# A change to a kernel

A Trainium2 kernel in raw Bass. Each change is traced through the code before it is run; then its result is given, and at the end why.

## The inputs

The reference program's inputs, by name, type and shape:

~~~text
x: float32 [4096, 256]
adj: int32 [4096, 4096]
L0_gnn_W: float32 [4, 256, 64]
L0_gnn_a: float32 [4, 128]
L0_gnn_b: float32 [4, 64]
L1_gnn_W: float32 [256, 256]
L1_gnn_b: float32 [256]
L1_gnn_a: float32 [256, 1]
L2_gnn_W: float32 [256, 256]
L2_gnn_a: float32 [512, 1]
L2_gnn_wtrans: float32 [512, 256]
L3_gnn_W: float32 [4, 256, 64]
L3_gnn_a: float32 [4, 128, 1]
~~~

## The kernel

This version passes the check below. Parts that the changes do not touch are left out, as marked.

~~~python
import concourse.bass as bass
from concourse import mybir
from contextlib import ExitStack
f32 = mybir.dt.float32
f32r = mybir.dt.float32r
bf16 = mybir.dt.bfloat16
fp16 = mybir.dt.float16
i32 = mybir.dt.int32
ALU = mybir.AluOpType
ACT = mybir.ActivationFunctionType
AXX = mybir.AxisListType.X
P = 128
N = 4096
D = 256
H = 4
O = D // H
T = N // P
B = 512
NB = N // B
TB = B // P
CH = 8
NC = T // CH
G = 4
E1 = D + 1
E2 = D + 2
EH = O + 1
QB, QZ = 3, 2
EZ = (QB + QZ) * EH
ZSCALE = 128.0
SC = D + 2 * H
EPS = 1e-5
BIG = 2.0 ** 125
def program(nc, x, adj, W0, a0, b0, W1, b1, a1, W2, a2, wtrans, W3, a3, out):
    RMAX = bass.bass_isa.ReduceOp.max
    ctx = ExitStack()
    with ctx:
        def tensors(scope):
            return lambda name, shape, dt: scope.enter_context(nc.sbuf_tensor(name, shape, dt))
        held = []
        def sem(name):
            held.append(nc.alloc_semaphore(name))
            return held[-1]
# ... lines 43 to 45 left out
                def _(pool):
                    nc.clear_and_free_semaphores(held)
            held.clear()
        def at(tile, i):
            return tile[(slice(None), bass.ds(i, 1)) + (slice(None),) * (len(tile.shape) - 2)].squeeze(1)
        def linker(eng, counter):
            count = [0]
            def link(ins, base=None):
                count[0] += 1
                ins.then_inc(counter, 1)
                eng.wait_ge(counter, count[0] if base is None else base + count[0])
            return link, count
        maskT = nc.dram_tensor("maskT_scratch", [NB, P, T * B], bf16, kind="Internal").ap()
        rows = nc.dram_tensor("rows_scratch", [H, N], f32, kind="Internal").ap()
        proj = nc.dram_tensor("proj_scratch", [2, P, 2 * SC], f32, kind="Internal").ap()
        sb = tensors(ctx)
        x_sb = sb("x_sb", [P, T, D], f32)
        identb = sb("identb", [P, P], bf16)
        zerob = sb("zerob", [P, P], bf16)
        mone = sb("mone", [P, TB], f32)
        sd = sb("sd", [P, T, 2 * H], f32)
# ... lines 67 to 71 left out
        colsum = sb("colsum", [P, 2, T], f32)
        acc = [ctx.enter_context(nc.psum_tensor(f"acc{i}", [P, 512], f32)) for i in range(4)]
        tp = [ctx.enter_context(nc.psum_tensor(f"tp{i}", [P, 512], f32)) for i in range(2)]
        fo = [ctx.enter_context(nc.psum_tensor(f"fo{i}", [P, 512], f32)) for i in range(2)]
        def setup():
# ... lines 77 to 81 left out
            with ExitStack() as scope, nc.Block() as block:
# ... lines 83 to 87 left out
                tmp = sb("tmp_s", [P, H, O], f32)
                ones = sb("ones_s", [P, P], f32)
                ident = sb("ident_s", [P, P], f32)
                @block.sync
                def _(sp):
                    for i, W in ((0, W0), (1, W3)):
                        for k in range(2):
                            sp.dma_start(wcat[i][:, k, 0:D].rearrange("p (h o) -> p h o", h=H),
                                         W[:, k * P:(k + 1) * P, :].rearrange("h p o -> p h o")).then_inc(w_loaded, 16)
                    sp.dma_start(w2s[:, :, :], W2.rearrange("(k p) o -> p k o", k=2)).then_inc(w_loaded, 16)
                    sp.dma_start(av[0][:, :, :], a0.partition_broadcast(P)).then_inc(w_loaded, 16)
                    sp.dma_start(av[1][:, :, :], a3.rearrange("h e z -> h (e z)").partition_broadcast(P)).then_inc(w_loaded, 16)
                    sp.dma_start(a2s[:, :], a2.rearrange("e z -> (e z)").partition_broadcast(P)).then_inc(w_loaded, 16)
                    sp.wait_ge(setup_done, 24)
                    for i in range(2):
                        sp.dma_start(proj[i], wcat[i][:, :, :].rearrange("p k c -> p (k c)")).then_inc(proj_stored, 16)
                    sp.wait_ge(proj_stored, 32)
                @block.scalar
                def _(act):
                    act.dma_start(x_sb[:, :, :], x.rearrange("(t p) d -> p t d", p=P)).then_inc(x_loaded, 16)
                    act.wait_ge(x_loaded, 16)
                @block.gpsimd
                def _(pool):
                    nc.gpsimd.memset(zerob[:, :], 0.0)
                    nc.gpsimd.memset(mone[:, :], -1.0)
                    nc.gpsimd.memset(ones[:, :], 1.0).then_inc(const_ready, 1)
                    pool.wait_ge(const_ready, 1)
                    nc.gpsimd.affine_select(out=ident[:, :], in_=ones[:, :], compare_op=ALU.is_equal, fill=0.0,
                                            base=0, pattern=[[-1, P]], channel_multiplier=1).then_inc(const_ready, 1)
                    pool.wait_ge(const_ready, 2)
                    nc.gpsimd.tensor_copy(identb[:, :], ident[:, :])
                @block.vector
                def _(dve):
                    link, _ = linker(dve, setup_done)
                    dve.wait_ge(w_loaded, 16 * 8)
                    for i in range(2):
                        for k in range(2):
                            for q in range(2):
                                link(nc.vector.tensor_tensor(tmp[:, :, :], wcat[i][:, k, 0:D].rearrange("p (h o) -> p h o", h=H),
                                                             av[i][:, :, q * O:(q + 1) * O], ALU.mult))
                                link(nc.vector.reduce_sum(wcat[i][:, k, D + H * q:D + H * (q + 1)], tmp[:, :, :], AXX))
                    tmp2 = tmp[:, :, :].rearrange("p h o -> p (h o)")
                    for k in range(2):
# ... lines 131 to 215 stand in the diff
            id_ready = sem(f"id_ready{l}")
            var_ready = sem(f"var_ready{l}")
            rstd_ready = sem(f"rstd_ready{l}")
            norm_ready = sem(f"norm_ready{l}")
            h_ready = sem(f"h_ready{l}")
            tr_done = sem(f"tr_done{l}")
            ht_ready = sem(f"ht_ready{l}")
            feat_done = sem(f"feat_done{l}")
            fo_free = sem(f"fo_free{l}")
            th_in = sem(f"th_in{l}")
            th_ready = sem(f"th_ready{l}")
            th_used = sem(f"th_used{l}")
            dots_used = sem(f"dots_used{l}")
# ... lines 229 to 234 stand in the diff
                hbuf = sb(f"hbuf{l}", [P, G, D], f32)
                hT = sb(f"hT{l}", [P, G, 2, P], f32)
                st6 = sb(f"st6_{l}", [P, T, 6], f32)
                mean = sb(f"mean{l}", [P, T], f32)
                gap = sb(f"gap{l}", [P, T], f32)
                vare = sb(f"vare{l}", [P, T], f32)
                rstd = sb(f"rstd{l}", [P, T], f32)
                nmr = sb(f"nmr{l}", [P, T], f32)
                bias = sb(f"bias{l}", [P, D], f32) if l < 2 else None
                a1_bc = sb("a1_bc", [P, D], f32) if l == 1 else None
                thin = sb("thin", [P, G, D], f32) if l == 1 else None
                th = sb("th", [P, G, D], f32) if l == 1 else None
                dots = sb("dots", [P, G, D], f32) if l == 1 else None
                junk = sb("dots_copy", [P, G, D], f32) if l == 1 else None
                NW = {0: 2, 1: 3, 2: 0, 3: 1}[l]
                @block.sync
                def _(sp):
# ... lines 252 to 260 stand in the diff
                    if l == 1:
                        nc.vector.memset(keep["F"][:, :, D:E1], 1.0)
                    elif l == 2:
                        for q, value in ((0, 1.0), (1, 0.0)):
                            nc.vector.memset(keep["X"][:, :, q, D:D + 1].bitcast(f32), value)
                            nc.vector.memset(keep["X"][:, :, q, D + 1:E2].bitcast(f32), 0.0)
                    else:
                        nc.vector.memset(keep["F"][:, :, :, O:EH], 1.0)
                    with dve.Fori(0, T) as t:
                        nc.vector.bn_stats(at(st6, t), at(x_sb, t)).then_inc(stat, 1)
                    dve.wait_ge(stat, T)
                    link, _ = linker(dve, chain)
                    link(nc.vector.tensor_tensor(gap[:, :], st6[:, :, 1], st6[:, :, 4], ALU.subtract))
                    link(nc.vector.scalar_tensor_tensor(out=vare[:, :], in0=gap[:, :], scalar=0.25, in1=gap[:, :],
                                                        op0=ALU.mult, op1=ALU.mult))
                    link(nc.vector.tensor_tensor(gap[:, :], st6[:, :, 2], st6[:, :, 5], ALU.add))
                    link(nc.vector.scalar_tensor_tensor(out=vare[:, :], in0=gap[:, :], scalar=1.0 / D, in1=vare[:, :],
                                                        op0=ALU.mult, op1=ALU.add))
                    link(nc.vector.tensor_tensor(mean[:, :], st6[:, :, 1], st6[:, :, 4], ALU.add))
                    nc.vector.tensor_scalar(vare[:, :], vare[:, :], EPS, None, ALU.add).then_inc(var_ready, 1)
                    dve.wait_ge(rstd_ready, 1)
                    nc.vector.scalar_tensor_tensor(out=nmr[:, :], in0=mean[:, :], scalar=-0.5, in1=rstd[:, :],
# ... lines 283 to 382 stand in the diff
            all_ready = sem(f"all_ready{l}")
            sub_ready = sem(f"sub_ready{l}")
            exp_ready = sem(f"exp_ready{l}")
            rr_ready = sem(f"rr_ready{l}")
            rt_done = sem(f"rt_done{l}")
            rT_ready = sem(f"rT_ready{l}")
            mh_ready = sem(f"mh_ready{l}")
            mean_done = sem(f"mean_done{l}")
            rows_stored = sem(f"rows_stored{l}")
            w_loaded = sem(f"wm_loaded{l}")
            bv_ready = sem(f"bv_ready{l}")
            zf_ready = sem(f"zf_ready{l}")
# ... lines 395 to 400 left out
            with ExitStack() as scope, nc.Block() as block:
                sb = tensors(scope)
                ident = sb(f"identm{l}", [P, P], f32)
                ones = sb(f"ones{l}", [P, P], f32)
                wr = sb(f"wm{l}", [P, 2, SC], f32)
# ... lines 406 to 412 left out
                if l != 2:
# ... lines 414 to 417 left out
                    Zh = Z[:, :, :, :].bitcast(fp16)
                @block.vector
                def _(dve):
                    link, count = linker(dve, chain)
                    nc.vector.tensor_copy(ident[:, :], identb[:, :])
                    nc.vector.memset(ones[:, :], 1.0)
                    if l == 2:
                        link(nc.vector.tensor_scalar(sd[:, :, 2:3], sd[:, :, 1:2], -1.0, None, ALU.mult))
                        nc.vector.reduce_max(red[:, 0:2], sd[:, :, 1:3].rearrange("p t h -> p h t"), AXX).then_inc(red_ready, 1)
                    else:
                        nc.vector.reduce_max(red[:, :], sd[:, :, H:2 * H].rearrange("p t h -> p h t"), AXX).then_inc(red_ready, 1)
                    link(nc.vector.reduce_sum(mh[:, :], colsum[:, :, :], AXX))
                    for k in range(2):
                        nc.vector.tensor_scalar(mhb[:, k, :], ones[:, :], mh[:, k:k + 1], 1.0 / N,
                                                ALU.mult, ALU.mult).then_inc(mh_ready, 1)
                    dve.wait_ge(all_ready, 1)
                    if l == 2:
                        nc.vector.tensor_tensor(dsh[:, :, 0:2], sd[:, :, 1:3],
                                                allred[:, 0:2].unsqueeze(1).to_broadcast([P, T, 2]), ALU.subtract).then_inc(sub_ready, 1)
# ... lines 437 to 439 left out
                    else:
                        nc.vector.tensor_tensor(dsh[:, :, :], sd[:, :, H:2 * H],
                                                allred[:, :].unsqueeze(1).to_broadcast([P, T, H]), ALU.subtract).then_inc(sub_ready, 1)
# ... lines 443 to 446 left out
                    nc.vector.tensor_copy(rT[0:NR, :], tp[0][0:NR, 0:P]).then_inc(rT_ready, 1)
                    if l != 2:
                        dve.wait_ge(exp_ready, 1)
                        nc.vector.tensor_tensor(bv[:, :, :], bco[:, :, :], vco[:, :, :], ALU.mult).then_inc(bv_ready, 1)
                        dve.wait_ge(bv_ready, 1)
                        nc.vector.tensor_scalar(vco[:, :, :], vco[:, :, :], ZSCALE, None, ALU.mult).then_inc(bv_ready, 1)
# ... lines 453 to 459 left out
                    else:
                        nc.vector.memset(meanbc[:, :, O:EH], 1.0)
                        nc.vector.tensor_copy(meanbc[:, :, 0:O], fo[0][:, 0:D].rearrange("p (h o) -> p h o", h=H))
                        dve.sem_inc(zf_free, G)
                        with dve.Fori(0, T // G) as t0:
                            for p in range(G):
# ... lines 466 to 469 left out
                                nc.vector.tensor_tensor(rest[:, p, :, :], bf[:, p, :, :], at(Z, t)[:, :, 0:EH],
                                                        ALU.subtract).then_inc(rest_ready, 1)
                            for p in range(G):
                                t = t0 * G + p
                                dve.wait_ge(second, t + 1)
                                nc.vector.tensor_tensor(at(Z, t)[:, :, 2 * EH:3 * EH], rest[:, p, :, :], at(Z, t)[:, :, EH:2 * EH],
                                                        ALU.subtract).then_inc(zf_free, 1)
                @block.gpsimd
                def _(pool):
                    pool.wait_ge(red_ready, 1)
                    nc.gpsimd.partition_all_reduce(allred[:, 0:n], red[:, 0:n], P, RMAX).then_inc(all_ready, 1)
                    if l != 2:
                        pool.wait_ge(bv_ready, 2)
                        with pool.Fori(0, T // G) as t0:
                            for p in range(G):
                                t = t0 * G + p
                                pool.wait_ge(zf_free, t + 1)
                                pool.sem_inc(bv_ready, 1)
                                nc.gpsimd.tensor_tensor(zf[:, p, :, :], at(F, t), at(vco, t).unsqueeze(2).to_broadcast([P, H, EH]), ALU.mult)
                                nc.gpsimd.tensor_tensor(bf[:, p, :, :], at(F, t), at(bv, t).unsqueeze(2).to_broadcast([P, H, EH]),
                                                        ALU.mult).then_inc(zf_ready, 1)
                @block.scalar
                def _(act):
                    act.wait_ge(sub_ready, 2)
                    if l == 2:
                        nc.scalar.activation(rr[:, 0:2, :], ssh[:, 0:2, :], ACT.Exp, scale=-0.8).then_inc(rr_ready, 1)
                        nc.scalar.activation(bco[:, :, 0:2], dsh[:, :, 0:2], ACT.Exp, scale=0.8)
                        nc.scalar.activation(vco[:, :, 0:2], dsh[:, :, 0:2], ACT.Exp, scale=0.2)
                    else:
                        nc.scalar.activation(rr[:, :, :], ssh[:, :, :], ACT.Exp, scale=-0.8).then_inc(rr_ready, 1)
                        nc.scalar.activation(bco[:, :, :], dsh[:, :, :], ACT.Exp, scale=0.8)
                        nc.scalar.activation(vco[:, :, :], dsh[:, :, :], ACT.Exp, scale=0.2).then_inc(exp_ready, 1)
                        with act.Fori(0, T // G) as t0:
                            for p in range(G):
                                t = t0 * G + p
                                act.wait_ge(zf_ready, t + 1)
                                nc.scalar.activation(at(Zh, t)[:, :, QB * EH:(QB + 1) * EH], zf[:, p, :, :], ACT.Copy).then_inc(first, 1)
                                nc.scalar.activation(at(Z, t)[:, :, 0:EH], bf[:, p, :, :], ACT.Copy).then_inc(first, 1)
                            for p in range(G):
                                t = t0 * G + p
                                act.wait_ge(rest_ready, t + 1)
                                nc.scalar.activation(at(Z, t)[:, :, EH:2 * EH], rest[:, p, :, :], ACT.Copy).then_inc(second, 1)
                @block.tensor
                def _(pe):
                    pe.wait_ge(mh_ready, 2)
                    if l != 2:
                        pe.wait_ge(w_loaded, 16)
                    for k in range(2):
                        if l == 2:
                            last = nc.tensor.matmul(fo[0][:, k * P:(k + 1) * P], mhb[:, k, :], ident[:, :], start=True, stop=True)
                        else:
                            last = nc.tensor.matmul(fo[0][:, 0:D], mhb[:, k, :], wr[:, k, 0:D], start=(k == 0), stop=(k == 1))
                    last.then_inc(mean_done, 1)
                    pe.wait_ge(rr_ready, 1)
                    nc.tensor.transpose(tp[0][0:NR, 0:P], rr[:, :, :].rearrange("p h t -> p (h t)")[:, 0:NR], ident[:, :]).then_inc(rt_done, 1)
                @block.sync
                def _(sp):
                    if l != 2:
                        sp.dma_start(wr[:, :, :].rearrange("p k c -> p (k c)"), proj[0 if l == 0 else 1]).then_inc(w_loaded, 16)
                    sp.wait_ge(rT_ready, 1)
                    sp.dma_start(rows.rearrange("h (t p) -> (h t) p", p=P)[0:NR, :], rT[0:NR, :]).then_inc(rows_stored, 16)
                    sp.wait_ge(rows_stored, 16)
        def gat(l, Z):
# ... lines 533 to 545 left out
            sp_step = sem(f"sp_step{l}")
            flag_turn = sem(f"flag_turn{l}")
            with ExitStack() as scope, nc.Block() as block:
                sb = tensors(scope)
                mask = sb(f"mask{l}", [P, T, B], bf16)
# ... lines 551 to 590 left out
                def _(act):
                    act.sem_inc(acc_free, TB)
                    def step(n, h, jp, slot):
                        act.wait_ge(used, n + 1)
                        for q in range(2):
                            last = nc.scalar.activation(cut[:, slot, 0, q, :], rbc[:, h % 2, :], ACT.Sigmoid,
                                                        bias=bco[:, bass.ds(jp * 2 + q, 1), h:h + 1].squeeze(1), scale=-BIG)
# ... lines 598 to 715 left out
                def _(dve):
                    nc.vector.reduce_max(red[:, :], e[:, 0, :], AXX).then_inc(red_ready, 1)
                    dve.wait_ge(all_ready, 1)
                    nc.vector.tensor_scalar(w[:, :], e[:, 0, :], allred[:, :], None, ALU.subtract).then_inc(sub_ready, 1)
                    dve.wait_ge(exp_ready, 1)
                    nc.vector.scalar_tensor_tensor(out=w[:, :], in0=e[:, 1, :], scalar=0.0, in1=w[:, :],
                                                   op0=ALU.not_equal, op1=ALU.mult).then_inc(w_ready, 1)
                    nc.vector.memset(Z1[:, :, :, E1:E2].bitcast(f32), 0.0)
                    with dve.Fori(0, T // G) as t0:
                        for p in range(G):
                            t = t0 * G + p
                            dve.wait_ge(hi_ready, t + 1)
                            nc.vector.scalar_tensor_tensor(out=Z1[:, bass.ds(t, 1), 1, 0:E1].squeeze(1), in0=at(F, t),
                                                           scalar=w[:, bass.ds(t, 1)],
                                                           in1=Z1[:, bass.ds(t, 1), 0, 0:E1].squeeze(1).bitcast(f32),
                                                           op0=ALU.mult, op1=ALU.subtract)
                @block.gpsimd
                def _(pool):
                    pool.wait_ge(red_ready, 1)
                    nc.gpsimd.partition_all_reduce(allred[:, :], red[:, :], P, RMAX).then_inc(all_ready, 1)
                @block.scalar
                def _(act):
                    act.wait_ge(sub_ready, 1)
                    nc.scalar.activation(w[:, :], w[:, :], ACT.Exp).then_inc(exp_ready, 1)
                    act.wait_ge(w_ready, 1)
                    with act.Fori(0, T // G) as t0:
                        for p in range(G):
                            t = t0 * G + p
                            nc.scalar.activation(Z1[:, bass.ds(t, 1), 0, 0:E1].squeeze(1), at(F, t), ACT.Copy,
                                                 scale=w[:, bass.ds(t, 1)]).then_inc(hi_ready, 1)
# ... lines 746 to 763 left out
                def _(sp):
                    def load_mask(b, c):
                        sp.dma_start(mask[:, c * CH:(c + 1) * CH, :], maskd[bass.ds(b, 1), :, c * CH:(c + 1) * CH, :].squeeze(0)
                                     ).then_inc(mask_loaded[c], 16)
                    for c in range(NC):
                        load_mask(0, c)
                    with sp.Fori(0, NB - 1) as b:
                        for c in range(NC):
                            sp.wait_ge(wide_ready, b * T + (c + 1) * CH)
                            sp.sem_inc(sp_step, 1)
                            load_mask(b + 1, c)
                @block.scalar
                def _(act):
                    with act.Fori(0, NB) as b:
                        for c in range(NC):
                            act.wait_ge(mask_loaded[c], 16 * b + 16)
                            act.sem_inc(act_step, 1)
                            with act.Fori(0, CH // R) as it:
                                for k in range(R):
                                    t = it * R + c * CH + k
                                    act.wait_ge(wide_used, b * T + t + 1)
                                    nc.scalar.activation(wide[:, k, :], at(mask, t), ACT.Copy).then_inc(wide_ready, 1)
# ... lines 786 to 840 left out
        def signed_attention(X):
# ... lines 842 to 863 left out
            with ExitStack() as scope, nc.Block() as block:
# ... lines 865 to 948 left out
                def _(act):
                    act.sem_inc(acc_free, TB)
                    def highs(u, s, t0, count):
                        with act.Fori(0, count // R) as it:
                            for k in range(R):
# ... lines 954 to 956 left out
                                nc.scalar.activation(Ghi[:, k, :], fac[:, k, :], ACT.Copy,
                                                     scale=vco[:, bass.ds(t, 1), s:s + 1].squeeze(1)).then_inc(hi_ready, 1)
# ... lines 959 to 991 left out
                def _(pe):
                    pe.sem_inc(used, R)
# ... lines 994 to 1001 left out
                    def products(u, t0, count):
                        with pe.Fori(0, count // R) as it:
                            for k in range(R):
                                t = it * R + t0 + k
                                for w, q in ((Ghi, 0), (Ghi, 1), (Glo, 0)):
# ... lines 1007 to 1010 left out
                                    for i in range(TB):
                                        last = nc.tensor.matmul(acc[i][:, 0:E2], w[:, k, i * P:(i + 1) * P],
                                                                X[:, bass.ds(t, 1), q, :].squeeze(1),
                                                                start=False, stop=False, skip_group_check=True)
                                last.then_inc(used, 1)
                    def closed():
                        for i in range(TB):
                            last = edge(i, False)
                        last.then_inc(acc_ready, 1)
                    def project(b):
                        pe.wait_ge(norm_ready, 2 * b + 2)
                        for i in range(TB + 1):
                            if i < TB:
                                for s in range(2):
                                    for k in range(2):
                                        last = nc.tensor.transpose(tp[i % 2][:, (s * 2 + k) * P:(s * 2 + k + 1) * P],
                                                                   e[:, s, i, k * P:(k + 1) * P], ident[:, :])
                                last.then_inc(turned, 1)
                            if i > 0:
                                pe.wait_ge(t_ready, b * TB + i)
                                p = (i - 1) % 2
                                for k in range(4):
                                    last = nc.tensor.matmul(fo[p][:, 0:D], eT[:, p, k, :], wt[:, k, :], start=(k == 0), stop=(k == 3))
                                last.then_inc(y_ready, 1)
# ... lines 1035 to 1050 left out
                def _(pool):
                    pool.sem_inc(elu_free, 2)
                    K = 5
                    def normalise(u, s):
# ... lines 1055 to 1057 left out
                        pool.sem_inc(flag_turn, 1)
# ... lines 1059 to 1062 left out
                        link(nc.gpsimd.tensor_tensor(es, es, fm[:, :, :], ALU.add), u * K)
                        link(nc.gpsimd.tensor_tensor(rc[:, :], es[:, :, D], mone[:, :], ALU.pow), u * K)
                        nc.gpsimd.tensor_tensor(es[:, :, 0:D], es[:, :, 0:D], rc[:, :].unsqueeze(2).to_broadcast([P, TB, D]),
                                                ALU.mult).then_inc(norm_ready, 1)
                        pool.wait_ge(norm_ready, u + 1)
                        pool.sem_inc(chain, 1)
                    def add(b):
                        for i in range(TB):
                            n = b * TB + i
                            pool.wait_ge(neg_ready, n + 1)
                            nc.gpsimd.tensor_tensor(neg[:, i % 2, :], neg[:, i % 2, :], mone[:, 0:1].to_broadcast([P, D]), ALU.add).then_inc(add_step, 1)
                            pool.wait_ge(add_step, 3 * n + 1)
                            nc.gpsimd.tensor_tensor(pos[:, i % 2, :], pos[:, i % 2, :], neg[:, i % 2, :], ALU.add).then_inc(add_step, 1)
                            pool.wait_ge(add_step, 3 * n + 2)
                            xs = x_sb[:, bass.ds(n, 1), :].squeeze(1)
                            nc.gpsimd.tensor_tensor(xs, xs, pos[:, i % 2, :], ALU.add).then_inc(add_step, 1)
                            pool.wait_ge(add_step, 3 * n + 3)
                            pool.sem_inc(elu_free, 1)
                    normalise(0, 0)
                    normalise(1, 1)
                    with pool.Fori(0, NB - 1) as b:
                        add(b)
                        normalise(b * 2 + 2, 0)
                        normalise(b * 2 + 3, 1)
                    add(NB - 1)
        def layer2():
            with ExitStack() as scope:
                X = tensors(scope)("X2", [P, T, 2, E2], f32r)
                features(2, None, 2, {"X": X})
                factors(2)
                signed_attention(X)
        def store_x():
            stored = sem("stored")
            with nc.Block() as block:
                @block.sync
                def _(sp):
                    sp.dma_start(out.rearrange("(t p) d -> p t d", p=P), x_sb[:, :, :]).then_inc(stored, 16)
                    sp.wait_ge(stored, 16)
        def gat_layer(l, bias):
            with ExitStack() as scope:
                Z = tensors(scope)(f"Z{l}", [P, T, H, EZ], bf16)
                with ExitStack() as inner:
                    F = tensors(inner)(f"F{l}", [P, T, H, EH], f32)
                    def load_w(sp, wr, b_, _, loaded):
# ... lines 1107 to 1117 stand in the diff
        clear_semaphores()
        layer2()
        clear_semaphores()
        gat_layer(3, None)
        store_x()
_INS = ["x", "adj", "L0_gnn_W", "L0_gnn_a", "L0_gnn_b", "L1_gnn_W", "L1_gnn_b", "L1_gnn_a",
        "L2_gnn_W", "L2_gnn_a", "L2_gnn_wtrans", "L3_gnn_W", "L3_gnn_a"]
def kernel(**inputs):
    import numpy as _np
    import concourse.bacc as _bacc
    from concourse import mybir as _mybir
    from concourse.bass_utils import run_bass_kernel_spmd as _run
# ... lines 1130 to 1135 left out
    args.append(nc.dram_tensor("out_x", (N, D), f32, kind="ExternalOutput").ap())
# ... lines 1137 to 1139 left out
~~~

## The check

Each version is built for the chip and then run in the instruction-level simulator with its race detector on. The run must end, and the outputs must be finite and agree with the reference within bounds. A version can fail by a data race, a semaphore race, a deadlock, NaN or inf, wrong values, a read of memory that it has not written, or a refusal by the build. The simulator fills memory that was never written with NaN and refuses most reads of bytes that still belong to an earlier tile.

## Change 1, to the kernel above

~~~diff
--- before.py
+++ after.py
@@ -131,85 +131,66 @@
                         for q in range(2):
                             link(nc.vector.tensor_tensor(tmp2, w2s[:, k, :], a2s[:, q * D:(q + 1) * D], ALU.mult))
                             link(nc.vector.reduce_sum(wa2[:, k, q:q + 1], tmp2, AXX))
-        def build_mask():
-            adj_loaded = [sem(f"adj_loaded{s}") for s in range(2)]
-            cast_done = sem("cast_done")
-            turned = sem("turned")
-            copied = sem("copied")
-            stored = [sem(f"mask_stored{s}") for s in range(2)]
-            half_free = sem("half_free")
-            sp_step = sem("sp_step_mask")
-            adj_t = adj.rearrange("(t p) j -> t p j", p=P)
-            slots = [tp[0], tp[1], fo[0], fo[1]]
-            with ExitStack() as scope, nc.Block() as block:
+        class MaskBuild:
+            def __init__(self, scope, stage):
                 sb = tensors(scope)
-                adj_sb = sb("adj_sb", [P, 2, N], i32)
-                adj16 = sb("adj16", [P, NC, CH * P], bf16)
-                stage = sb("stage", [P, 2, T, B], bf16)
-                def row_tiles(eng, body, after=None):
-                    with eng.Fori(0, NB // 2) as pair:
-                        for s in range(2):
-                            b = pair * 2 + s
-                            for it in range(TB):
-                                body(b * TB + it, b, s, it)
-                            if after:
-                                after(b, s)
-                @block.sync
-                def _(sp):
-                    def load(t, b, s, it):
-                        sp.wait_ge(cast_done, NC * t + NC)
-                        sp.sem_inc(sp_step, 1)
-                        sp.dma_start(adj_sb[:, it % 2, :], adj_t[bass.ds(t, 1)].squeeze(0)).then_inc(adj_loaded[it % 2], 16)
-                    row_tiles(sp, load)
-                @block.scalar
-                def _(act):
-                    act.sem_inc(cast_done, 2 * NC)
-                    def cast(t, b, s, it):
-                        act.wait_ge(adj_loaded[it % 2], 8 * (b * TB + it - it % 2) + 16)
-                        for c in range(NC):
-                            act.wait_ge(turned, t * NC + c + 1)
-                            nc.scalar.activation(adj16[:, c, :], adj_sb[:, it % 2, c * CH * P:(c + 1) * CH * P],
-                                                 ACT.Relu).then_inc(cast_done, 1)
-                    row_tiles(act, cast)
-                @block.tensor
-                def _(pe):
-                    pe.sem_inc(turned, NC)
-                    def turn(t, b, s, it):
-                        for c in range(NC):
-                            pe.wait_ge(cast_done, t * NC + c + 1 + 2 * NC)
-                            pe.wait_ge(copied, t * NC + c + 1)
-                            for q in range(CH):
-                                last = nc.tensor.transpose(slots[c][:, :].bitcast(bf16)[:, q * P:(q + 1) * P],
-                                                           adj16[:, c, q * P:(q + 1) * P], identb[:, :])
-                            last.then_inc(turned, 1)
-                    row_tiles(pe, turn)
-                @block.vector
-                def _(dve):
-                    dve.sem_inc(copied, NC)
-                    def copy(t, b, s, it):
-                        if it == 0:
-                            dve.wait_ge(half_free, b + 1)
-                        for c in range(NC):
-                            dve.wait_ge(turned, t * NC + c + 1 + NC)
-                            nc.vector.tensor_scalar(stage[:, s, c * CH:(c + 1) * CH, it * P:(it + 1) * P],
-                                                    slots[c][:, :].bitcast(bf16).rearrange("p (q i) -> p q i", q=CH),
-                                                    0.0, None, ALU.is_gt).then_inc(copied, 1)
-                    row_tiles(dve, copy)
-                @block.gpsimd
-                def _(pool):
-                    pool.sem_inc(half_free, 2)
-                    with pool.Fori(0, NB // 2) as pair:
-                        for s in range(2):
-                            b = pair * 2 + s
-                            pool.wait_ge(copied, (b * TB + TB) * NC + NC)
-                            pool.sem_inc(sp_step, 1)
-                            pool.dma_start(maskT[bass.ds(b, 1)].squeeze(0), stage[:, s, :, :].rearrange("p t i -> p (t i)")
-                                           ).then_inc(stored[s], 16)
-                            pool.wait_ge(stored[s], 16 * pair + 16)
-                            pool.sem_inc(half_free, 1)
-        def features(l, load_w, n, keep):
-            tps = [tp[0], tp[1], acc[0], acc[1]]
-            fos = [fo[0], fo[1], acc[2], acc[3]]
+                self.stage = stage
+                self.adj_sb = sb("adj_sb", [P, 2, N], i32)
+                self.adj16 = sb("adj16", [P, NC, CH * P], bf16)
+                self.slots = [tp[0], tp[1]]
+                self.adj_loaded = [sem(f"adj_loaded{s}") for s in range(2)]
+                self.cast_done = sem("cast_done")
+                self.turned = sem("turned")
+                self.copied = sem("copied")
+                self.half_free = sem("half_free")
+                self.stored = [sem(f"mask_stored{s}") for s in range(2)]
+                self.sp_step = sem("sp_step_mask")
+            def load(self, sp):
+                adj_t = adj.rearrange("(t p) j -> t p j", p=P)
+                with sp.Fori(0, T // 2) as pair:
+                    for p in range(2):
+                        t = pair * 2 + p
+                        sp.wait_ge(self.cast_done, NC * t + NC)
+                        sp.sem_inc(self.sp_step, 1)
+                        sp.dma_start(self.adj_sb[:, p, :], adj_t[bass.ds(t, 1)].squeeze(0)).then_inc(self.adj_loaded[p], 16)
+            def cast(self, act, b, s):
+                for it in range(TB):
+                    t = b * TB + it
+                    act.wait_ge(self.adj_loaded[it % 2], 8 * (t - it % 2) + 16)
+                    for c in range(NC):
+                        act.wait_ge(self.turned, t * NC + c + 1)
+                        nc.scalar.activation(self.adj16[:, c, :], self.adj_sb[:, it % 2, c * CH * P:(c + 1) * CH * P],
+                                             ACT.Relu).then_inc(self.cast_done, 1)
+            def turn(self, pe, b, s):
+                for it in range(TB):
+                    t = b * TB + it
+                    for c in range(NC):
+                        pe.wait_ge(self.cast_done, t * NC + c + 1 + 2 * NC)
+                        pe.wait_ge(self.copied, t * NC + c + 1)
+                        for q in range(CH):
+                            last = nc.tensor.transpose(self.slots[c % 2][:, :].bitcast(bf16)[:, q * P:(q + 1) * P],
+                                                       self.adj16[:, c, q * P:(q + 1) * P], identb[:, :])
+                        last.then_inc(self.turned, 1)
+            def copy(self, dve, b, s):
+                for it in range(TB):
+                    t = b * TB + it
+                    if it == 0:
+                        dve.wait_ge(self.half_free, b + 1)
+                    for c in range(NC):
+                        dve.wait_ge(self.turned, t * NC + c + 1 + NC)
+                        nc.vector.tensor_scalar(self.stage[:, s, c * CH:(c + 1) * CH, it * P:(it + 1) * P],
+                                                self.slots[c % 2][:, :].bitcast(bf16).rearrange("p (q i) -> p q i", q=CH),
+                                                0.0, None, ALU.is_gt).then_inc(self.copied, 1)
+            def store(self, pool, b, s):
+                pool.wait_ge(self.copied, (b * TB + TB) * NC + 2)
+                pool.sem_inc(self.sp_step, 1)
+                pool.dma_start(maskT[bass.ds(b, 1)].squeeze(0), self.stage[:, s, :, :].rearrange("p t i -> p (t i)")
+                               ).then_inc(self.stored[s], 16)
+                pool.wait_ge(self.stored[s], 8 * (b - s) + 16)
+                pool.sem_inc(self.half_free, 1)
+        def features(l, load_w, n, keep, stage=None):
+            tps = [fo[p // 2][:, p % 2 * D:(p % 2 + 1) * D] for p in range(G)]
+            fos = acc
             stat = sem(f"stat{l}")
             chain = sem(f"norm_chain{l}")
             w_loaded = sem(f"wr_loaded{l}")
@@ -229,6 +210,7 @@
             x_biased = sem(f"x_biased{l}")
             with ExitStack() as scope, nc.Block() as block:
                 sb = tensors(scope)
+                mask = MaskBuild(scope, stage) if stage is not None else None
                 wr = sb(f"wr{l}", [P, 2, n], f32) if l != 2 else wa2
                 ident = sb(f"ident{l}", [P, P], f32)
                 mhalf = sb(f"mhalf{l}", [P, T], f32)
@@ -252,9 +234,13 @@
                     if NW:
                         load_w(sp, wr, bias, a1_bc, w_loaded)
                         sp.wait_ge(w_loaded, 16 * NW)
+                    if mask:
+                        mask.load(sp)
                 @block.vector
                 def _(dve):
                     dve.sem_inc(fo_free, G)
+                    if mask:
+                        dve.sem_inc(mask.copied, 2)
                     if l == 1:
                         dve.sem_inc(th_used, G)
                     nc.vector.tensor_copy(ident[:, :], identb[:, :]).then_inc(id_ready, 1)
@@ -283,100 +269,122 @@
                                                    op0=ALU.mult, op1=ALU.mult).then_inc(norm_ready, 1)
                     if NW:
                         dve.wait_ge(w_loaded, 16 * NW)
-                    with dve.Fori(0, T // G) as t0:
-                        for p in range(G):
-                            t = t0 * G + p
-                            dve.wait_ge(feat_done, t + G + 1)
-                            if l == 1:
-                                dve.wait_ge(th_used, t + 1)
-                                nc.vector.tensor_tensor(thin[:, p, :], fos[p][:, 0:D], bias[:, :], ALU.add).then_inc(th_in, 1)
-                                nc.vector.tensor_copy(at(keep["F"], t)[:, 0:D], fos[p][:, 0:D]).then_inc(fo_free, 1)
-                            elif l == 2:
-                                hi = keep["X"][:, bass.ds(t, 1), 0, 0:D].squeeze(1)
-                                nc.vector.tensor_copy(hi, hbuf[:, p, :]).then_inc(th_in, 1)
-                                nc.vector.tensor_copy(at(sd, t)[:, 0:2], fos[p][:, 0:2])
-                                dve.wait_ge(th_in, t + 1)
-                                nc.vector.tensor_tensor(keep["X"][:, bass.ds(t, 1), 1, 0:D].squeeze(1), hbuf[:, p, :],
-                                                        hi.bitcast(f32), ALU.subtract).then_inc(fo_free, 1)
-                            else:
-                                nc.vector.tensor_copy(at(keep["F"], t)[:, :, 0:O], fos[p][:, 0:D].rearrange("p (h o) -> p h o", h=H))
-                                nc.vector.tensor_copy(at(sd, t), fos[p][:, D:SC]).then_inc(fo_free, 1)
-                        if l == 1:
+                    with dve.Fori(0, T // G // 2) as pair:
+                        for s in range(2):
+                            t0 = pair * 2 + s
                             for p in range(G):
                                 t = t0 * G + p
-                                dve.wait_ge(th_ready, t + 1)
-                                dve.wait_ge(dots_used, t + 1)
-                                nc.vector.tensor_tensor(dots[:, p, :], th[:, p, :], a1_bc[:, :], ALU.mult).then_inc(th_used, 1)
+                                dve.wait_ge(feat_done, t + G + 1)
+                                if l == 1:
+                                    dve.wait_ge(th_used, t + 1)
+                                    nc.vector.tensor_tensor(thin[:, p, :], fos[p][:, 0:D], bias[:, :], ALU.add).then_inc(th_in, 1)
+                                    nc.vector.tensor_copy(at(keep["F"], t)[:, 0:D], fos[p][:, 0:D]).then_inc(fo_free, 1)
+                                elif l == 2:
+                                    hi = keep["X"][:, bass.ds(t, 1), 0, 0:D].squeeze(1)
+                                    nc.vector.tensor_copy(hi, hbuf[:, p, :]).then_inc(th_in, 1)
+                                    nc.vector.tensor_copy(at(sd, t)[:, 0:2], fos[p][:, 0:2])
+                                    dve.wait_ge(th_in, t + 1)
+                                    nc.vector.tensor_tensor(keep["X"][:, bass.ds(t, 1), 1, 0:D].squeeze(1), hbuf[:, p, :],
+                                                            hi.bitcast(f32), ALU.subtract).then_inc(fo_free, 1)
+                                else:
+                                    nc.vector.tensor_copy(at(keep["F"], t)[:, :, 0:O], fos[p][:, 0:D].rearrange("p (h o) -> p h o", h=H))
+                                    nc.vector.tensor_copy(at(sd, t), fos[p][:, D:SC]).then_inc(fo_free, 1)
+                            if l == 1:
+                                for p in range(G):
+                                    t = t0 * G + p
+                                    dve.wait_ge(th_ready, t + 1)
+                                    dve.wait_ge(dots_used, t + 1)
+                                    nc.vector.tensor_tensor(dots[:, p, :], th[:, p, :], a1_bc[:, :], ALU.mult).then_inc(th_used, 1)
+                            if mask:
+                                mask.copy(dve, t0, s)
                 @block.gpsimd
                 def _(pool):
                     nc.gpsimd.memset(mhalf[:, :], -0.5).then_inc(x_biased, 1)
                     pool.wait_ge(x_biased, 1)
                     pool.wait_ge(var_ready, 1)
                     nc.gpsimd.tensor_tensor(rstd[:, :], vare[:, :], mhalf[:, :], ALU.pow).then_inc(rstd_ready, 1)
-                    if l == 0:
+                    if mask:
+                        pool.sem_inc(mask.half_free, 2)
                         pool.wait_ge(w_loaded, 16 * NW)
-                        with pool.Fori(0, T) as t:
-                            pool.wait_ge(h_ready, t + 1)
-                            pool.sem_inc(x_biased, 1)
-                            nc.gpsimd.tensor_tensor(at(x_sb, t), at(x_sb, t), bias[:, :], ALU.add)
+                        with pool.Fori(0, T // G // 2) as pair:
+                            for s in range(2):
+                                t0 = pair * 2 + s
+                                for p in range(G):
+                                    t = t0 * G + p
+                                    pool.wait_ge(h_ready, t + 1)
+                                    pool.sem_inc(x_biased, 1)
+                                    nc.gpsimd.tensor_tensor(at(x_sb, t), at(x_sb, t), bias[:, :], ALU.add)
+                                mask.store(pool, t0, s)
                 @block.scalar
                 def _(act):
                     act.sem_inc(ht_ready, G)
+                    if mask:
+                        act.sem_inc(mask.cast_done, 2 * NC)
                     if l == 1:
                         act.sem_inc(dots_used, G)
                     act.wait_ge(norm_ready, 1)
-                    with act.Fori(0, T // G) as t0:
-                        for p in range(G):
-                            t = t0 * G + p
-                            act.wait_ge(tr_done, t + 1)
-                            if l == 2:
-                                act.wait_ge(fo_free, t + 1)
-                            nc.scalar.activation(hbuf[:, p, :], at(x_sb, t), ACT.Relu, bias=nmr[:, bass.ds(t, 1)],
-                                                 scale=rstd[:, bass.ds(t, 1)]).then_inc(h_ready, 1)
-                        for p in range(G):
-                            t = t0 * G + p
-                            act.wait_ge(tr_done, t + G + 1)
-                            act.wait_ge(feat_done, t + 1)
-                            for k in range(2):
-                                last = nc.scalar.activation(hT[:, p, k, :], tps[p][:, k * P:(k + 1) * P], ACT.Copy,
-                                                            accum_out=colsum[:, k, bass.ds(t, 1)])
-                            last.then_inc(ht_ready, 1)
-                        if l == 1:
+                    with act.Fori(0, T // G // 2) as pair:
+                        for s in range(2):
+                            t0 = pair * 2 + s
                             for p in range(G):
                                 t = t0 * G + p
-                                act.wait_ge(th_in, t + 1)
-                                act.wait_ge(th_used, t + 1)
-                                nc.scalar.activation(th[:, p, :], thin[:, p, :], ACT.Tanh,
-                                                     accum_out=keep["e"][:, 1, bass.ds(t, 1)]).then_inc(th_ready, 1)
+                                act.wait_ge(tr_done, t + 1)
+                                if l == 2:
+                                    act.wait_ge(fo_free, t + 1)
+                                nc.scalar.activation(hbuf[:, p, :], at(x_sb, t), ACT.Relu, bias=nmr[:, bass.ds(t, 1)],
+                                                     scale=rstd[:, bass.ds(t, 1)]).then_inc(h_ready, 1)
                             for p in range(G):
                                 t = t0 * G + p
-                                act.wait_ge(th_used, t + G + 1)
-                                nc.scalar.activation(junk[:, p, :], dots[:, p, :], ACT.Copy,
-                                                     accum_out=keep["e"][:, 0, bass.ds(t, 1)]).then_inc(dots_used, 1)
+                                act.wait_ge(tr_done, t + G + 1)
+                                act.wait_ge(feat_done, t + 1)
+                                for k in range(2):
+                                    last = nc.scalar.activation(hT[:, p, k, :], tps[p][:, k * P:(k + 1) * P], ACT.Copy,
+                                                                accum_out=colsum[:, k, bass.ds(t, 1)])
+                                last.then_inc(ht_ready, 1)
+                            if l == 1:
+                                for p in range(G):
+                                    t = t0 * G + p
+                                    act.wait_ge(th_in, t + 1)
+                                    act.wait_ge(th_used, t + 1)
+                                    nc.scalar.activation(th[:, p, :], thin[:, p, :], ACT.Tanh,
+                                                         accum_out=keep["e"][:, 1, bass.ds(t, 1)]).then_inc(th_ready, 1)
+                                for p in range(G):
+                                    t = t0 * G + p
+                                    act.wait_ge(th_used, t + G + 1)
+                                    nc.scalar.activation(junk[:, p, :], dots[:, p, :], ACT.Copy,
+                                                         accum_out=keep["e"][:, 0, bass.ds(t, 1)]).then_inc(dots_used, 1)
+                            if mask:
+                                mask.cast(act, t0, s)
                 @block.tensor
                 def _(pe):
                     pe.sem_inc(tr_done, G)
+                    if mask:
+                        pe.sem_inc(mask.turned, NC)
                     pe.sem_inc(feat_done, G)
                     pe.wait_ge(id_ready, 1)
                     if NW:
                         pe.wait_ge(w_loaded, 16 * NW)
-                    with pe.Fori(0, T // G) as t0:
-                        for p in range(G):
-                            t = t0 * G + p
-                            pe.wait_ge(h_ready, t + 1)
-                            pe.wait_ge(ht_ready, t + 1)
-                            for k in range(2):
-                                last = nc.tensor.transpose(tps[p][:, k * P:(k + 1) * P],
-                                                           hbuf[:, p, k * P:(k + 1) * P], ident[:, :])
-                            last.then_inc(tr_done, 1)
-                        for p in range(G):
-                            t = t0 * G + p
-                            pe.wait_ge(ht_ready, t + G + 1)
-                            pe.wait_ge(fo_free, t + 1)
-                            for k in range(2):
-                                last = nc.tensor.matmul(fos[p][:, 0:n], hT[:, p, k, :], wr[:, k, 0:n],
-                                                        start=(k == 0), stop=(k == 1))
-                            last.then_inc(feat_done, 1)
+                    with pe.Fori(0, T // G // 2) as pair:
+                        for s in range(2):
+                            t0 = pair * 2 + s
+                            for p in range(G):
+                                t = t0 * G + p
+                                pe.wait_ge(h_ready, t + 1)
+                                pe.wait_ge(ht_ready, t + 1)
+                                for k in range(2):
+                                    last = nc.tensor.transpose(tps[p][:, k * P:(k + 1) * P],
+                                                               hbuf[:, p, k * P:(k + 1) * P], ident[:, :])
+                                last.then_inc(tr_done, 1)
+                            for p in range(G):
+                                t = t0 * G + p
+                                pe.wait_ge(ht_ready, t + G + 1)
+                                pe.wait_ge(fo_free, t + 1)
+                                for k in range(2):
+                                    last = nc.tensor.matmul(fos[p][:, 0:n], hT[:, p, k, :], wr[:, k, 0:n],
+                                                            start=(k == 0), stop=(k == 1))
+                                last.then_inc(feat_done, 1)
+                            if mask:
+                                mask.turn(pe, t0, s)
         def factors(l, F=None, Z=None):
             chain = sem(f"chain{l}")
             red_ready = sem(f"red_ready{l}")
@@ -1107,11 +1115,11 @@
                         sp.dma_start(wr[:, :, :].rearrange("p k c -> p (k c)"), proj[0 if l == 0 else 1]).then_inc(loaded, 16)
                         if bias is not None:
                             sp.dma_start(b_[:, :], bias.rearrange("h o -> (h o)").partition_broadcast(P)).then_inc(loaded, 16)
-                    features(l, load_w, SC, {"F": F})
+                    stage = Z[:, :, :, :].rearrange("p t h e -> p (t h e)")[:, 0:2 * T * B].rearrange("p (s t i) -> p s t i", s=2, t=T)
+                    features(l, load_w, SC, {"F": F}, stage if l == 0 else None)
                     factors(l, F, Z)
                 gat(l, Z)
         setup()
-        build_mask()
         gat_layer(0, b0)
         clear_semaphores()
         layer1()
~~~

### Trace

1. Hunks in order.
- `build_mask` becomes class `MaskBuild`. `slots` shrinks from four banks to tp0 and tp1, `stage` is passed in, and `copied` credits drop from NC to 2.
- In `features`, `tps` becomes 256-column halves of fo0 and fo1, and `fos` becomes acc0..acc3.
- A `mask` object is made, adding adj_sb and adj16 to the scope.
- SP gains `mask.load`. DVE gains 2 credits on `copied`.
- The DVE, Pool, ACT and PE loops become 4 pairs of s, with copy, store, cast and turn appended.
- `gat_layer` views Z as `stage`, and `build_mask()` is removed.

2. Constants: T=32, G=4, TB=4, NB=8, NC=4, CH=8. `T // G // 2` is 4, so t0 runs 0..7 and serves as b. Tile t = 4*t0+p covers 0..31, and b*TB+it covers the same range.

3. Do the slot counts follow the halving? Number the turns n = 4t+c; the slot is c%2 = n%2. `wait_ge(self.copied, t * NC + c + 1)` starts from 2 credits. n=0 and n=1 pass at once. n=2 needs 3, which is copy 0. n=127 needs 128, which is copies 0..125, so slot n-2 has been read. Each turn writes 8*128 bf16 = 2048 bytes, one bank.

4. adj16 has four slots. Cast n waits `turned` n+1 over 4 credits: n=4 needs 5, turn 0; n=127 needs 128, turn 123. Turn n waits cast_done n+9 over 8 credits, which is cast n. Copy n waits turned n+5, which is turn n. All three are exact.

5. adj_sb: load t waits 4t+4 over 8 credits. t=2 needs 12, the four casts of tile 0; t=31 needs 128, the casts through tile 29. Cast waits 8*(t-it%2)+16: t=0 gives 16, t=1 gives 16 on the other semaphore, t=2 gives 32, t=31 gives 256, the sixteenth load of slot 1. A later load of one slot starts only after the earlier one was consumed, so its DMA increments do not mix.

6. Stage: copy at b waits half_free b+1 over 2 credits. b=2 needs 3, store 0; b=7 needs 8, store 5. Store waits copied 16b+18, all sixteen copies of b plus 2 credits. Its DMA wait is 8*(b-s)+16: b=0 gives 16, b=2 gives 32, b=7 with s=1 gives 64, the fourth store of that half. Pool waits out every store, so none outlives the block.

7. Can interleaving deadlock? In group 0, ACT issues four Relus, the four hT pairs, then casts. Cast 4 needs turn 0. PE reaches turn 0 after its matmuls, whose ht_ready has been supplied and whose fo_free has G credits. Turn 2 needs copy 0; DVE reaches it after feat_done 5..8, already made by PE. Copies of b=2 need store 0; Pool reaches that after h_ready 4. In group 7 each dependency again points to earlier work of the same group or a former one. No cycle appears.

8. Is the stage view legal and free? Z holds 32*4*325 = 41600 bf16 per partition, and the view takes 2*32*512 = 32768. `features` writes F, not Z, and `factors` opens another block afterwards. The bytes are written by `copy` before `store` reads them. The mask is first needed in `gat`, after these stores. For layer 3 the stage argument is None, so its view is unused.

9. Space in layer 0 features:
- x_sb 32768, F 33280, Z 83200, adj_sb 32768 and adj16 8192.
- wr 2112, ident 512, mhalf 128, hbuf 4096, hT 4096, st6 768, five [P,T] arrays 640, bias 1024.
- Small printed persistent tensors, about 1808.
The sum is 205392 bytes against about 208 KiB usable. Lines 67-71 are left out, so the total cannot be closed; about 7.4 KiB remain for them.

10. Pool's bias add to x_sb follows `h_ready` t+1, after ACT read that tile. The earlier bn_stats reads finished before `norm_ready`, on which ACT waits. The add keeps its order. Pool never touches PSUM; its store reads SBUF.

11. PSUM operands: `fos[p][:, 0:n]` with n=264 fits one acc bank. acc, tp and fo have disjoint uses within this block. DVE reads acc[p] while PE may write acc[p+1], a different bank. Turns in tp0 and tp1 hold whole banks, and copy n is joined to turn n+2 by `copied`.

12. Now tps: tps[0] is fo0 columns 0:256 and tps[1] is fo0 columns 256:512; tps[2] and tps[3] share fo1 likewise. Is PE's write to one half ordered with ACT's read of the other? Group 0, PE:
- p=0 waits h_ready 1 and ht_ready 1, writes fo0[0:256], and tr_done becomes 5.
- p=1 waits h_ready 2 and ht_ready 2, the latter met by the G credits, and writes fo0[256:512].

ACT, after its four Relus, runs `act.wait_ge(tr_done, t + G + 1)`. At t=0 this is 5, tile 0's transpose alone. It then reads fo0[0:256] on all partitions. No semaphore holds that read until the p=1 transpose ends, which makes tr_done 6. The same gap exists at p=2: ACT waits 7 and reads fo1 while tile 3 may be writing fo1[256:512].

13. Can queue order close it? h_ready 4 shows the Relus are finished but says nothing of PE completion. PE needs two fp32 transposes per tile and runs behind ACT, so the window may really open. In the removed lines the four tps were four tensors in four banks, so the same threshold sufficed. The bytes are disjoint, but the Trainium skill's PSUM page says that TensorE writing and ScalarE reading one bank and quadrant at once collide even at disjoint columns, and that guarding must go by bank.

14. Across groups: tile 4's transpose waits h_ready 5, made by a Relu behind all hT copies on ACT's strict FIFO. That boundary is ordered. The defect stays inside a group, and recurs in all eight groups and in layers 1, 2 and 3. Layer 2's extra fo_free wait, before the Relus, counts the DVE's work on the previous group's tiles and does not cover it.

15. Accumulation bits: the fp32 transposes into the two halves do not accumulate, so clearing the bank's bits changes no data. Values would therefore be right if no collision occurred.

16. Weighing: the mask pipeline's counts, stage aliasing and progress all close. The unordered pair in fo0, PE writing tps[1] against ACT reading tps[0], is the first fault met, in layer 0's first group. It depends on bank-level checking, since no byte overlaps, so a pass remains possible. The forecast is a PSUM bank conflict.

Verdict before the run: it fails with a data race (chance of passing: 40 in 100).

### Result

The version failed with a data race.

~~~text
PsumBankConflict: PSUM bank conflict (core 0): Activation READ(fo0) and the earlier PE WRITE(fo0) both use PSUM bank 6, partitions 0-31, and nothing orders them: the earlier instruction is PE instruction #4 and engine Activation is only synchronized with PE instructions through #2.
Prior Instruction I-1114 :  PE Matmult out=[dt.float32@fo0_set+384:[[512, 128], [1, 128]]] in=[dt.float32@ident0_set:[[128, 128], [1, 128]], dt.float32@hbuf0_set+384:[[1024, 128], [1, 128]]] start_tensor_calc=True stop_tensor_calc=True is_transpose=True tile_size=(128, 128) tile_position=(0, 0)  update:S[tr_done0]++1
Current Instruction I-759 : ACT Activation out=[dt.float32@hT0_set:[[1024, 128], [1, 128]], dt.float32@colsum_set:R[Activation_tmp_757][[64, 128], [1, 1]]] in=[dt.float32@fo0_set:[[512, 128], [1, 128]], 0, 1, 0] func=ActivationFunctionType.Copy 
~~~

## Trying a fix

Step 12 found this fault. PE instruction #4, writing `fo0_set+384`, is tile 1's second transpose; Activation, synchronized only through #2, tile 0's second, reads `fo0`. Each `tr_done` wait must cover both tiles of its bank: 6 at p=0, 8 at p=2 in group 0.

~~~diff
--- before.py
+++ after.py
@@ -336,5 +336,5 @@
                             for p in range(G):
                                 t = t0 * G + p
-                                act.wait_ge(tr_done, t + G + 1)
+                                act.wait_ge(tr_done, t + G + 2 - p % 2)
                                 act.wait_ge(feat_done, t + 1)
                                 for k in range(2):
~~~

Both transposes into a bank now end before ACT reads either half: the group 0 waits become 6, 6, 8, 8. The odd tile's transpose needs only its Relu and the previous group's hT copies, so no cycle arises. The next group's writes already follow those copies through `h_ready`. No space is added. The remaining risk is a fault in the interleaved mask build that the first conflict hid; its printed counts close. Chance of passing: 85 in 100.

The patched version passed the check.

The run confirms the raised `tr_done` wait and shows no second fault; the patched version was not run on a chip. The patch cures the fault, in every layer that calls `features`. "Each `tr_done` wait" is too wide: `act.wait_ge(tr_done, t + 1)` guards `hbuf`, not a bank. Given up is the overlap of an even tile's hT copies with the odd tile's transposes.

## Why change 1 failed

The rule is that PSUM is guarded by bank and quadrant, not by bytes; it comes from the PSUM page of the Trainium skill, and the check applies it. Before the change the list `[tp[0], tp[1], acc[0], acc[1]]` gave each tile its own bank, so a wait for one tile was enough.

By that page, colliding readers mostly get wrong data and the hardware raises `PSUM_COLLISION`, though near the edge of the overlap the data can be wrong without that error.

The trace in hindsight. The forecast was right, and step 12 decided it. The patched version adds no wait on the PE side and passes, which bears out step 14: the group boundary is ordered, because `h_ready` 5 comes from a Relu behind the hT copies on ACT. The pass also shows that the space suffices, which step 9 had to leave open because lines 67-71 are left out.

To carry over. When a change packs tiles that had separate PSUM banks into halves of one bank, recheck each cross-engine wait by bank: any two accesses of the bank by different engines that share a quadrant must be ordered, in either direction, even where no byte overlaps. Here each read waits for the writes of both halves, and the next write waits for both reads.
